# A change to a kernel

A Trainium2 kernel in raw Bass. Each change is traced through the code before it is run; then its result is given, and at the end why.

## The inputs

The reference program's inputs, by name, type and shape:

~~~text
L0_attn_x: float32 [8, 1024, 256]
L0_attn_w_attn: float32 [256, 768]
L0_attn_w_proj: float32 [256, 256]
L0_ffn_router_weight: float32 [64, 256]
L0_ffn_expert_bias: float32 [64]
L0_ffn_w1: float32 [64, 256, 128]
L0_ffn_w2: float32 [64, 128, 256]
L0_ffn_sw1: float32 [512, 256]
L0_ffn_sw2: float32 [256, 512]
L1_attn_W_qkv: float32 [256, 768]
L1_attn_b_qkv: float32 [768]
L1_attn_W_out: float32 [256, 256]
L1_attn_b_out: float32 [256]
L1_ffn_router_w: float32 [256, 8]
L1_ffn_router_bias: float32 []
L1_ffn_gate_w: float32 [8, 256, 128]
L1_ffn_up_w: float32 [8, 256, 128]
L1_ffn_down_w: float32 [8, 128, 256]
L1_ffn_s_gate_w: float32 [256, 512]
L1_ffn_s_up_w: float32 [256, 512]
L1_ffn_s_down_w: float32 [512, 256]
~~~

## The kernel

This version passes the check below. Parts that the changes do not touch are left out, as marked.

~~~python
import concourse.bass as bass
from concourse import mybir
from contextlib import ExitStack
fp32 = mybir.dt.float32
f32r = mybir.dt.float32r
bf16 = mybir.dt.bfloat16
u32 = mybir.dt.uint32
i32 = mybir.dt.int32
ALU = mybir.AluOpType
ACT = mybir.ActivationFunctionType
AX = mybir.AxisListType
B, T, C = 8, 1024, 256
N = B * T
NH, HD = 16, 16
P = 128
KC = C // P
BLK = 512
TPB = BLK // P
# ... lines 19 to 23 left out
E0, K0, F0, SF0 = 64, 6, 128, 512
CAP = 2 * ((512 * K0 + E0 - 1) // E0)
E1, K1, F1, SF1 = 8, 4, 128, 512
XW = C + E0
EPS = 1e-5
def take(eng, *pairs):
    for sem, n in pairs:
        eng.sem_inc(sem, -n)
class Phase:
    def __init__(self, nc, name):
        self.nc, self.name, self.ctx, self.sems = nc, name, ExitStack(), []
    def sb(self, name, shape, dt=fp32):
        return self.ctx.enter_context(self.nc.sbuf_tensor(f"{self.name}_{name}", shape, dt))
    def ps(self, name, shape, dt=fp32):
        return self.ctx.enter_context(self.nc.psum_tensor(f"{self.name}_{name}", shape, dt))
    def sem(self, name):
        self.sems.append(self.nc.alloc_semaphore(f"{self.name}_{name}"))
        return self.sems[-1]
# ... lines 42 to 47 left out
def phase_qkv(nc, x_d, w_d, qh_d, ql_d, kh_d, kl_d, v_d):
    with Phase(nc, "qkv") as ph:
# ... lines 50 to 52 left out
        ident = ph.sb("ident", [P, P])
# ... lines 54 to 60 left out
        xh = ph.sb("xh", [P, KC, BLK], f32r)
        xl = ph.sb("xl", [P, KC, BLK], f32r)
# ... lines 63 to 68 left out
        w_loaded = ph.sem("w_loaded")
# ... lines 70 to 78 left out
        xt_ready = ph.sem("xt_ready")
# ... lines 80 to 89 left out
        stored = [ph.sem(f"stored{j}") for j in range(2)]
# ... lines 91 to 95 left out
        with nc.Block() as block:
            @block.sync
            def _(e):
                e.dma_start(wf[:], w_d).then_inc(w_loaded, 16)
                def load(b, j):
                    e.dma_start(x[:, j], x_v[b, j]).then_inc(x_loaded[j], 16)
                def store(b, j):
                    for c in range(4):
                        e.wait_ge(qkl_ready, c + 1)
                        e.sem_inc(qk_free, 1)
                    for d, s, c in ((qh_d, oh, 0), (kh_d, oh, 2), (ql_d, ol, 0), (kl_d, ol, 2)):
                        e.dma_start(rows(d)[b, j], s[:, j, c:c + 2].bitcast(fp32)).then_inc(stored[j], 16)
                    e.wait_ge(v_out, 2)
                    e.sem_inc(v_free, 1)
                    for t in range(TPB):
                        e.dma_start(v_v[b, j, t], vo[:, j, t].rearrange("p (g h) d -> p g (h d)", g=NG)
                                    ).then_inc(stored[j], 16)
                    take(e, (qkl_ready, 4), (v_out, 2))
# ... lines 114 to 190 left out
            def _(e):
# ... lines 192 to 194 left out
                with e.Fori(0, 2 * B):
# ... lines 196 to 209 left out
                    for t in range(TPB):
# ... lines 211 to 216 left out
                        if t == TPB - 1:
                            i.then_inc(xhl_free, 1)
                            e.drain().then_inc(v_ready, 1)
                    take(e, (xn_ready, TPB), (xhl_ready, 1), (qk_free, 4), (v_free, 1))
def phase_softmax_attention(nc, qh_d, ql_d, kh_d, kl_d, v_d, o_d):
    G = B * NG
    NBUF = 3
# ... lines 224 to 226 left out
    with Phase(nc, "att") as ph:
# ... lines 228 to 263 left out
        LOOPS = (G - 4) // NBUF
# ... lines 265 to 282 left out
        def shares():
            order = list(range(MEND, len(steps))) + list(range(MEND))
            load = [keys(q, h) * len(heads) + 96 for q, h, heads in pieces]
# ... lines 286 to 305 left out
        with nc.Block() as block:
            @block.sync
            def _(e):
                def maxima_row(j):
                    return qs[SR:SR + 1, j].bitcast(fp32).rearrange("o h (k p) -> o (h k) p", p=P)
                def load(g, j):
                    for name, dst, parts in (("qh", qs, (0, 1)), ("ql", qs, (2, 3)),
                                             ("kh", ks, (0, 2)), ("kl", ks, (1, 3))):
                        for r in parts:
                            e.dma_start(dst[r * HD:(r + 1) * HD, j].bitcast(fp32), src_rows[name][g]
                                        ).then_inc(stack_loaded[j], 16)
                    e.dma_start(vs[:, j], v_rows[g]).then_inc(stack_loaded[j], 16)
                    e.dma_start(maxima_row(j), zero[:]).then_inc(stack_loaded[j], 16)
# ... lines 319 to 371 left out
            def _(e):
# ... lines 373 to 382 left out
                with e.Fori(0, G):
# ... lines 384 to 388 left out
                    e.drain().then_inc(pieces_done, 1)
# ... lines 390 to 395 left out
            def _(e):
                def maxima():
                    e.wait_ge(maxt_ready, 1)
                    e.activation(nmt[:], e_ps[0:32, 0, 1, BLK - P:BLK], ACT.Copy, scale=-1.0).then_inc(nmt_ready, 1)
                    take(e, (maxt_ready, 1))
                def outputs(h, products_done):
                    e.wait_ge(pv_done, products_done)
                    e.wait_ge(ot_stored[h], 16)
                    e.activation(ot[:, h], o_ps[:], ACT.Copy).then_inc(ot_ready, 1)
# ... lines 405 to 433 left out
            def _(e):
# ... lines 435 to 478 left out
                def group(j, first, more, more2):
# ... lines 480 to 482 left out
                    for s in range(len(steps)):
                        exponentials(s, first)
# ... lines 485 to 493 left out
                        if s % 2 and not (first and s < 2 * LAG):
# ... lines 495 to 513 left out
                with e.Fori(0, LOOPS):
                    for j in range(NBUF):
                        group((j + 1) % NBUF, False, True, True)
                for g in range(NBUF * LOOPS + 1, G):
                    group(g % NBUF, False, g + 1 < G, g + 2 < G)
                for s in range(2):
                    exponentials(s, False)
                for u in range(-LAG, 0):
                    products(G % NBUF, u)
class Chain:
    def __init__(self, eng, sem):
        self.eng, self.sem, self.n = eng, sem, 0
    def __call__(self, ins):
        ins.then_inc(self.sem, 1)
        self.n += 1
        self.eng.wait_ge(self.sem, self.n)
# ... lines 530 to 536 stand in the diff
    step(e.affine_select(out=ident[:], in_=ident[:], compare_op=ALU.not_equal, fill=1.0, base=0,
                         pattern=[[-1, ident.shape[0]]], channel_multiplier=1))
def split_weights(e, step, wf, wh, wl):
    step(e.tensor_copy(wh[:], wf[:]))
    step(e.tensor_tensor(wl[:], wf[:], wh[:].bitcast(fp32), ALU.subtract))
def parts3(ah, al, bh, bl):
    return ((ah, bh), (ah, bl), (al, bh))
def product(e, out, lhs, rhs, n_k, first=True, last=True, **kw):
    terms = [(a(k), b(k)) for k in range(n_k) for a, b in parts3(lhs[0], lhs[1], rhs[0], rhs[1])]
    for n, (a, b) in enumerate(terms):
        i = e.matmul(out, a, b, start=first and n == 0, stop=last and n == len(terms) - 1, **kw)
    return i
def variance(e, step, src, st, mv, ve, var_ready):
# ... lines 550 to 555 left out
    e.tensor_scalar(ve[:], mv[:, :, 1], EPS, None, ALU.add).then_inc(var_ready, 1)
def scaling(e, mv, rs, nmr, rstd_ready, signal):
    e.wait_ge(rstd_ready, 1)
    e.scalar_tensor_tensor(nmr[:], mv[:, :, 0], -1.0, rs[:], ALU.mult, ALU.mult).then_inc(signal, 1)
    take(e, (rstd_ready, 1))
def pipeline(e, stages):
    last = 2 * B - 1
    def blocks(n):
        return [((n - s) // 2, (n - s) % 2) if 0 <= n - s <= last else None for s in range(4)]
    for n in (0, 1, 2, 3):
        stages(*blocks(n))
    with e.Fori(2, B) as i:
        stages((i, 0), (i - 1, 1), (i - 1, 0), (i - 2, 1))
        stages((i, 1), (i, 0), (i - 1, 1), (i - 1, 0))
    for n in (last + 1, last + 2, last + 3):
        stages(*blocks(n))
def phase_project_route(nc, layer, o_d, x_d, wp_d, rw_d, rb_d, yb_d, xo_d, xh_d, xl_d, xg_d, rt_d):
    E, K, NB = (E0, K0, E0) if layer == 0 else (E1, K1, 1)
    with Phase(nc, f"prj{layer}") as ph:
# ... lines 575 to 578 left out
        ident = ph.sb("ident", [P, P])
# ... lines 580 to 594 left out
        xn = ph.sb("xn", [P, 2, TPB, XW])
        xh = ph.sb("xh", [P, 2, KC, BLK], f32r)
        xl = ph.sb("xl", [P, 2, KC, BLK], f32r)
        sc = ph.sb("sc", [P, TPB, E])
        sb = ph.sb("sb", [P, TPB, E + 8 - K])
# ... lines 600 to 605 left out
        o_ps = ph.ps("o_ps", [P, 2, NG, P])
        t_ps = ph.ps("t_ps", [P, KC, BLK])
        y_ps = ph.ps("y_ps", [P, TPB, C])
        l_ps = ph.ps("l_ps", [P, TPB, E])
# ... lines 610 to 618 left out
        w_loaded = ph.sem("w_loaded")
# ... lines 620 to 630 left out
        y_ready = ph.sem("y_ready")
        y_free = ph.sem("y_free")
# ... lines 633 to 660 left out
        with nc.Block() as block:
            @block.sync
            def _(e):
# ... lines 664 to 667 left out
                def stages(a, b, c, d, loads=True):
# ... lines 669 to 673 left out
                    if d is not None:
                        if layer == 0:
                            e.wait_ge(weights_ready, 1)
                            e.dma_start(tiles(xg_d[0:N])[d[0], d[1]], xn[:, d[1]]).then_inc(r_stored[d[1]], 16)
# ... lines 678 to 681 left out
                    if c is not None:
# ... lines 683 to 685 left out
                        e.dma_start(turned(xh_d)[c[0], j], xh[:, j].bitcast(fp32)).then_inc(x_stored[j], 16)
                        e.dma_start(turned(xl_d)[c[0], j], xl[:, j].bitcast(fp32)).then_inc(x_stored[j], 16)
# ... lines 688 to 691 left out
                e.dma_start(wf[:, :, 0:C], wp_d).then_inc(w_loaded, 16)
                e.dma_start(wf[:, :, C:C + E], rw_d).then_inc(w_loaded, 16)
                e.dma_start(rbias[:], rb_d.rearrange("(o n) -> o n", o=1).broadcast_to((P, NB))).then_inc(w_loaded, 16)
                if layer == 1:
                    e.dma_start(ybias[:], yb_d.rearrange("(o n) -> o n", o=1).broadcast_to((P, C))
                                ).then_inc(w_loaded, 16)
# ... lines 698 to 731 left out
            def _(e):
                step = Chain(e, dve_chain)
                e.wait_ge(w_loaded, 48 if layer == 0 else 64)
# ... lines 735 to 739 left out
                def residual(j):
                    e.wait_ge(x_loaded[j], 16)
                    e.wait_ge(yn_ready, 1)
                    e.sem_inc(y_free, 1)
# ... lines 744 to 746 left out
                def projected():
                    e.wait_ge(y_ready, 1)
# ... lines 749 to 800 left out
                def stages(a, b, c, d):
# ... lines 802 to 815 left out
                    if a is not None:
                        e.wait_ge(ah_ready, 1)
                        e.tensor_tensor(al[:], t_ps[:], ah[:].bitcast(fp32), ALU.subtract).then_inc(al_ready, 1)
# ... lines 819 to 827 left out
            def _(e):
# ... lines 829 to 831 left out
                def stages(a, b, c, d):
# ... lines 833 to 858 left out
                    if a is not None:
                        e.wait_ge(att_turned, 1)
                        e.activation(ah[:], t_ps[:], ACT.Copy).then_inc(ah_ready, 1)
                        take(e, (att_turned, 1))
                    if c is not None:
                        e.wait_ge(xn_turned, 1)
                        e.activation(xh[:, c[1]], t_ps[:], ACT.Copy).then_inc(xh_ready, 1)
                        take(e, (xn_turned, 1))
                    if d is not None:
                        e.wait_ge(choice_turned, 1)
                        e.activation(rt[:, d[1]], r_ps[:], ACT.Copy).then_inc(rt_ready, 1)
# ... lines 870 to 875 left out
            def _(e):
                e.wait_ge(pe_consts, 2)
                e.sem_inc(y_free, 1)
                def turn(src, ready):
                    for t in range(TPB):
                        e.wait_ge(ready, t + 1)
                        for k in range(KC):
                            i = e.transpose(t_ps[:, k, t * P:(t + 1) * P], src[:, t, k * P:(k + 1) * P], ident[:])
                    return i
                def stages(a, b, c, d):
                    if b is not None:
                        e.wait_ge(al_ready, 1)
                        e.wait_ge(y_free, 1)
                        for t in range(TPB):
                            cols = slice(t * P, (t + 1) * P)
                            i = product(e, y_ps[:, t], (lambda k: ah[:, k, cols], lambda k: al[:, k, cols]),
                                        (lambda k: wh[:, k, 0:C], lambda k: wl[:, k, 0:C]), KC)
                        i.then_inc(y_ready, 1)
                        take(e, (al_ready, 1), (y_free, 1))
                    if a is not None:
                        e.wait_ge(o_loaded[a[1]], 16)
                        for t in range(TPB):
                            if t >= 2:
                                e.wait_ge(att_ready, t - 1)
                            for g in range(NG):
                                i = e.transpose(o_ps[:, t % 2, g], o[:, a[1], g, t * P:(t + 1) * P], ident[:])
                            i.then_inc(o_turned, 1)
                        take(e, (o_loaded[a[1]], 16))
                    if d is not None:
                        e.wait_ge(xhl_relayed, 1)
                        for t in range(TPB):
                            cols = slice(t * P, (t + 1) * P)
                            i = product(e, l_ps[:, t], (lambda k: xh[:, d[1], k, cols], lambda k: xl[:, d[1], k, cols]),
# ... lines 909 to 911 left out
                    if a is not None:
                        turn(att, att_ready).then_inc(att_turned, 1)
                        e.sem_inc(o_free, 1)
                        take(e, (att_ready, TPB))
                    if c is not None:
                        if a is not None:
                            e.wait_ge(al_ready, 1)
                        turn(xn[:, c[1]], xn_ready).then_inc(xn_turned, 1)
                        take(e, (xn_ready, TPB))
                    if d is not None:
                        e.wait_ge(choice_ready, 1)
                        for t in range(TPB):
                            i = e.transpose(r_ps[:, t * P:(t + 1) * P], mask[:, t], ident[:])
                        i.then_inc(choice_turned, 1)
                        take(e, (choice_ready, 1))
                pipeline(e, stages)
DUMMY = CAP
def phase_shared_and_slots(nc, xh_d, xl_d, s1_d, s2_d, mt_d, acc0_d, acc1_d, xg_d, slots):
    HALF = N // 2
    ROUNDS = CAP // 8
    with Phase(nc, "shf") as ph:
        w1f = ph.sb("w1f", [P, KC, SF0])
        w1h = ph.sb("w1h", [P, KC, SF0], f32r)
        w1l = ph.sb("w1l", [P, KC, SF0], f32r)
        NF = SF0 // P
        w2f = ph.sb("w2f", [P, NF, C])
        w2h = ph.sb("w2h", [P, NF, C], f32r)
        w2l = ph.sb("w2l", [P, NF, C], f32r)
# ... lines 940 to 947 stand in the diff
        early = ph.sb("early", [P, HALF])
        val = ph.sb("val", [P, CAP])
        both = ph.sb("both", [E0, 2, CAP])
        first = ph.sb("first", [E0, CAP])
        slot_no = ph.sb("slot_no", [E0, CAP])
        ident = ph.sb("ident", [P, P])
        h_ps = ph.ps("h_ps", [P, NF, BLK])
        y_ps = ph.ps("y_ps", [P, TPB, C])
        i_ps = ph.ps("i_ps", [CAP, E0])
        w_loaded = ph.sem("w_loaded")
        w_split = ph.sem("w_split")
        pool_chain = ph.sem("pool_chain")
        dve_chain = ph.sem("dve_chain")
        loaded = [ph.sem(f"loaded{j}") for j in range(2)]
# ... lines 962 to 965 left out
        moved = ph.sem("moved")
        local_ready = ph.sem("local_ready")
        list_ready = ph.sem("list_ready")
        list_turned = ph.sem("list_turned")
        h_ready = ph.sem("h_ready")
        h_free = ph.sem("h_free")
        hg_ready = ph.sem("hg_ready")
        gelu_done = ph.sem("gelu_done")
        hl_ready = ph.sem("hl_ready")
        y_ready = ph.sem("y_ready")
        out_ready = ph.sem("out_ready")
        y_free = ph.sem("y_free")
        stored = [ph.sem(f"stored{j}") for j in range(2)]
# ... lines 979 to 982 left out
        acc1_v = acc1_d[0:N].rearrange("(n p r) c -> n p (r c)", p=P, r=ZR)
        with nc.Block() as block:
            @block.sync
            def _(e):
                def load(b, j):
                    e.dma_start(xh[:, j].bitcast(fp32), turned(xh_d)[b, j]).then_inc(loaded[j], 16)
                    e.dma_start(xl[:, j].bitcast(fp32), turned(xl_d)[b, j]).then_inc(loaded[j], 16)
                def store(b, j):
                    e.wait_ge(out_ready, 1)
                    e.sem_inc(y_free, 1)
                    e.dma_start(acc0_v[b, j], out[:, j]).then_inc(stored[j], 16)
                    take(e, (out_ready, 1))
                e.dma_start(w1f[:], s1_d).then_inc(w_loaded, 16)
# ... lines 996 to 1005 stand in the diff
            def _(e):
                step = Chain(e, pool_chain)
                identity(e, step, ident)
                step(e.memset(zero[:], 0.0))
                e.sem_inc(zeros_ready, 1)
                step(e.iota(early[:], [[-1, HALF]], base=HALF, channel_multiplier=0,
                            allow_small_or_imprecise_dtypes=True))
                e.sem_inc(iotas_ready, 1)
                step(e.iota(slot_no[:], [[1, CAP]], base=0, channel_multiplier=0,
                            allow_small_or_imprecise_dtypes=True))
                e.sem_inc(iotas_ready, 1)
                step.close()
# ... lines 1018 to 1024 stand in the diff
                step = Chain(e, dve_chain)
                e.wait_ge(w_loaded, 32)
                split_weights(e, step, w1f, w1h, w1l)
                split_weights(e, step, w2f, w2h, w2l)
                e.sem_inc(w_split, 1)
                e.wait_ge(choice_loaded, 32)
                e.wait_ge(iotas_ready, 2)
                step(e.tensor_tensor(key[:], key[:], early[:], ALU.mult))
                def largest(dst, src):
                    for r in range(ROUNDS):
                        step(e.max(dst[:, 8 * r:8 * r + 8], src))
                        step(e.match_replace(src, dst[:, 8 * r:8 * r + 8], src, -1.0))
                largest(val[:], key[:])
                step(e.tensor_scalar(first[:], val[0:E0], 0.0, float(HALF), ALU.is_gt, ALU.mult))
                step(e.tensor_scalar(val[:], val[:], 0.0, None, ALU.max))
                step(e.tensor_tensor(both[:, 0], val[0:E0], first[:], ALU.add))
                e.sem_inc(local_ready, 1)
                e.wait_ge(moved, 16)
                largest(first[:], both[:].rearrange("e h c -> e (h c)"))
                step(e.tensor_scalar(first[:], first[:], 0.0, None, ALU.max))
                step(e.tensor_scalar(both[:, 0], first[:], 0.0, None, ALU.is_equal))
                step(e.tensor_tensor(both[:, 0], both[:, 0], slot_no[:], ALU.mult))
                step(e.tensor_scalar(first[:], first[:], -1.0, float(N), ALU.mult, ALU.add))
                e.tensor_tensor(first[:], first[:], both[:, 0], ALU.add).then_inc(list_ready, 1)
                e.wait_ge(list_turned, 1)
                step(e.tensor_copy(slots[:], i_ps[:]))
            @block.scalar
            def _(e):
                for h in range(2):
                    e.dma_start(key[h * E0:(h + 1) * E0], mt_d[:, h * HALF:(h + 1) * HALF]).then_inc(choice_loaded, 16)
                e.wait_ge(zeros_ready, 1)
                for n in range(N // (P * ZR)):
                    e.dma_start(acc1_v[n], zero[:]).then_inc(zeros_stored, 16)
                for d in (acc0_d, acc1_d):
                    e.dma_start(d[N:N + DUMMY], zero[0:DUMMY, 0:C]).then_inc(zeros_stored, 16)
# ... lines 1060 to 1212 stand in the diff
    step.settle()
    for t in range(TPB):
        e.bn_aggr(mv[:, t], st[:, t])
    step.settle()
    e.tensor_scalar(ve[:], mv[:, :, 1], EPS, None, ALU.add).then_inc(var_ready, 1)
    e.wait_ge(rstd_ready, 1)
    e.scalar_tensor_tensor(nmr[:], mv[:, :, 0], -1.0, rs[:], ALU.mult, ALU.mult).then_inc(signal, 1)
    take(e, (rstd_ready, 1))
def phase_linear_qkv(nc, x1_d, acc0_d, acc1_d, w_d, bqk_d, bv_d, x2_d, fq_d, fqh_d, fql_d, fkh_d, fkl_d, fkt_d, v_d):
    FE = 1e-4
    with Phase(nc, "lqk") as ph:
        wf = ph.sb("wf", [P, KC, 3 * C])
        wh = ph.sb("wh", [P, KC, 3 * C], f32r)
        wl = ph.sb("wl", [P, KC, 3 * C], f32r)
# ... lines 1227 to 1229 left out
        ident = ph.sb("ident", [P, P])
# ... lines 1231 to 1240 left out
        xh = ph.sb("xh", [P, KC, BLK], f32r)
        xl = ph.sb("xl", [P, KC, BLK], f32r)
# ... lines 1243 to 1249 left out
        t_ps = ph.ps("t_ps", [P, 2, BLK])
        qk = ph.ps("qk", [P, 4, BLK])
        vp = ph.ps("vp", [P, TPB, C])
        w_loaded = ph.sem("w_loaded")
# ... lines 1254 to 1258 left out
        loaded = [ph.sem(f"loaded{j}") for j in range(2)]
# ... lines 1260 to 1281 left out
        stored = ph.sem("stored")
# ... lines 1283 to 1289 left out
        with nc.Block() as block:
            @block.sync
            def _(e):
                def load(b, j):
                    e.dma_start(a0[:, j], tiles(acc0_d[0:N])[b, j]).then_inc(loaded[j], 16)
                    e.dma_start(a1[:, j], tiles(acc1_d[0:N])[b, j]).then_inc(loaded[j], 16)
                    e.dma_start(x1[:, j], tiles(x1_d)[b, j]).then_inc(loaded[j], 16)
                def store(b, j):
                    e.wait_ge(phi_ready, 4)
                    e.sem_inc(phi_relayed, 1)
                    e.dma_start(tiles(x2_d)[b, j], x1[:, j]).then_inc(stored, 16)
                    e.dma_start(turned(fq_d)[b, j], phi[:, 0:2]).then_inc(stored, 16)
                    e.wait_ge(vo_ready, 1)
                    for f in range(2):
                        for t in range(TPB):
                            e.dma_start(v_v[b, j, f, t], vo[:, t, 8 * f:8 * f + 8].rearrange("p h d -> p (h d)")
                                        ).then_inc(stored, 16)
                    e.wait_ge(ol_ready, 4)
                    for d, s, c in ((fqh_d, oh, 0), (fkh_d, oh, 2), (fql_d, ol, 0), (fkl_d, ol, 2)):
                        e.dma_start(turned(d)[b, j], s[:, c:c + 2].bitcast(fp32)).then_inc(stored, 16)
                    e.wait_ge(kt_ready, 1)
                    for f in range(2):
                        e.dma_start(kt_v[b, j, f], kt[:, f]).then_inc(stored, 16)
                    take(e, (phi_ready, 4), (vo_ready, 1), (ol_ready, 4), (kt_ready, 1))
                e.dma_start(wf[:], w_d).then_inc(w_loaded, 16)
                e.dma_start(bqk[:], bqk_d).then_inc(w_loaded, 16)
                e.dma_start(bv[:], bv_d.rearrange("(o n) -> o n", o=1).broadcast_to((P, C))).then_inc(w_loaded, 16)
# ... lines 1317 to 1327 left out
            def _(e):
# ... lines 1329 to 1335 left out
                with e.Fori(0, B):
                    for j in range(2):
                        e.wait_ge(loaded[j], 48)
                        e.tensor_tensor(a0[:, j], a0[:, j], a1[:, j], ALU.add).then_inc(sum_ready, 1)
# ... lines 1340 to 1349 left out
            def _(e):
                step = Chain(e, dve_chain)
                e.wait_ge(w_loaded, 48)
# ... lines 1353 to 1360 left out
                with e.Fori(0, B):
                    for j in range(2):
# ... lines 1363 to 1368 left out
                        e.tensor_tensor(xl[:], t_ps[:], xh[:].bitcast(fp32), ALU.subtract).then_inc(xl_ready, 1)
                        for c in range(4):
# ... lines 1371 to 1374 left out
                            e.drain().then_inc(drained, 1)
                        e.wait_ge(v_ready, 1)
                        e.tensor_tensor(vo[:, :, :, 0:HD].rearrange("p t h d -> p t h d"),
                                        vp[:].rearrange("p t (h d) -> p t h d", d=HD),
                                        bv[:].rearrange("p (h d) -> p h d", d=HD).unsqueeze(1)
                                        .broadcast_to((P, TPB, NH, HD)), ALU.add).then_inc(vo_ready, 1)
# ... lines 1381 to 1383 left out
            def _(e):
                e.wait_ge(bias_ready, 1)
                e.sem_inc(stored, STORES)
                with e.Fori(0, B):
                    for j in range(2):
# ... lines 1389 to 1398 left out
                        e.activation(xh[:], t_ps[:], ACT.Copy).then_inc(xh_ready, 1)
                        e.wait_ge(stored, STORES)
                        e.sem_inc(loads_due, 1)
                        for c in range(4):
# ... lines 1403 to 1406 left out
                            if c:
                                e.wait_ge(drained, c)
                                e.activation(oh[:, c - 1], phi[:, c - 1], ACT.Copy).then_inc(oh_ready, 1)
                        e.wait_ge(drained, 4)
                        e.activation(oh[:, 3], phi[:, 3], ACT.Copy).then_inc(oh_ready, 1)
# ... lines 1412 to 1416 left out
                e.wait_ge(stored, STORES)
            @block.tensor
            def _(e):
                e.wait_ge(pe_consts, 2)
                with e.Fori(0, 2 * B):
# ... lines 1422 to 1427 left out
                    for c in range(4):
                        cols = slice(c * P, (c + 1) * P)
                        product(e, qk[:, c], (lambda k: wh[:, k, cols], lambda k: wl[:, k, cols]),
                                (lambda k: xh[:, k], lambda k: xl[:, k]), KC).then_inc(qk_ready, 1)
                    for t in range(TPB):
                        cols = slice(t * P, (t + 1) * P)
# ... lines 1434 to 1442 left out
def phase_linear_attention(nc, fq_d, fqh_d, fql_d, fkh_d, fkl_d, fkt_d, v_d, o_d):
    G, F = 2 * B, 8
    NBUF = 2
    with Phase(nc, "lin") as ph:
# ... lines 1447 to 1464 left out
        loaded = [ph.sem(f"loaded{j}") for j in range(NBUF)]
# ... lines 1466 to 1480 left out
        with nc.Block() as block:
            @block.sync
            def _(e):
                def load(g, j):
                    for dst, name in ((qx[0], "fqh"), (qx[1], "fql")):
                        for h in range(F):
                            e.dma_start(dst[h * HD:(h + 1) * HD, j, h].bitcast(fp32),
                                        rows[name][g, h * HD:(h + 1) * HD]).then_inc(loaded[j], 16)
                    e.dma_start(kk[0][:, j].bitcast(fp32), rows["fkh"][g]).then_inc(loaded[j], 16)
                    e.dma_start(kk[1][:, j].bitcast(fp32), rows["fkl"][g]).then_inc(loaded[j], 16)
                    e.dma_start(fq[:, j], rows["fq"][g]).then_inc(loaded[j], 16)
                    e.dma_start(kt[:, j], kt_rows[g]).then_inc(loaded[j], 16)
                    e.dma_start(vs[:, j], v_rows[g]).then_inc(loaded[j], 16)
# ... lines 1494 to 1556 left out
            def _(e):
                def chunk_scores(j, c):
                    cols = slice(c * P, (c + 1) * P)
# ... lines 1560 to 1565 left out
                def chunk_outputs(j, c):
                    cols = slice(c * P, (c + 1) * P)
# ... lines 1568 to 1595 left out
def phase_gated_ffn(nc, xh_d, xl_d, x3_d, wt_d, weights, out_d):
    NCH = E1 + SF1 // P
    gw_d, sgw_d, uw_d, suw_d, dw_d, sdw_d = weights
    with Phase(nc, "ffn") as ph:
# ... lines 1600 to 1603 left out
        xh = ph.sb("xh", [P, 2, KC, BLK], f32r)
        xl = ph.sb("xl", [P, 2, KC, BLK], f32r)
# ... lines 1606 to 1609 left out
        hh = ph.sb("hh", [P, 3, BLK], f32r)
        hl = ph.sb("hl", [P, 3, BLK], f32r)
# ... lines 1612 to 1619 left out
        y_ps = ph.ps("y_ps", [P, 2, TPB, C])
# ... lines 1621 to 1626 left out
        w_loaded = [ph.sem(f"w_loaded{j}") for j in range(2)]
# ... lines 1628 to 1632 left out
        hl_ready = ph.sem("hl_ready")
        gu_free = ph.sem("gu_free")
        y_ready = ph.sem("y_ready")
# ... lines 1636 to 1639 left out
        out_ready = ph.sem("out_ready")
        stored = [ph.sem(f"stored{j}") for j in range(2)]
# ... lines 1642 to 1648 left out
        with nc.Block() as block:
            @block.sync
            def _(e):
                def load(b, j):
                    e.dma_start(xh[:, j].bitcast(fp32), turned(xh_d)[b, j]).then_inc(x_loaded[j], 16)
                    e.dma_start(xl[:, j].bitcast(fp32), turned(xl_d)[b, j]).then_inc(x_loaded[j], 16)
                    e.dma_start(wt[:, j], wt_rows[b, j].unsqueeze(0).broadcast_to((P, E1, BLK))
                                ).then_inc(w_loaded[j], 16)
                    e.dma_start(x3[:, j], tiles(x3_d)[b, j]).then_inc(w_loaded[j], 16)
                def store(b, j):
                    e.wait_ge(out_ready, 1)
                    e.dma_start(tiles(out_d)[b, j], yn[:, j]).then_inc(stored[j], 16)
                    take(e, (out_ready, 1))
# ... lines 1662 to 1683 left out
            def _(e):
# ... lines 1685 to 1701 left out
                def hidden(j, prev):
                    e.wait_ge(w_loaded[j], 32)
                    for c in range(NCH):
                        e.wait_ge(gate_ready, c + 1)
                        e.wait_ge(u_ready, c + 1)
                        product_ = e.tensor_tensor(hid[:, c % 2], gate[:, c % 2], u_ps[:, c % 2], ALU.mult)
                        if c < E1:
                            step(product_)
                            e.sem_inc(gu_free, 1)
                            e.tensor_tensor(hid[:, c % 2], hid[:, c % 2], wt[:, j, c], ALU.mult).then_inc(hid_ready, 1)
                        else:
                            product_.then_inc(hid_ready, 1)
                        e.wait_ge(hh_ready, c + 1)
                        if c >= E1:
                            e.sem_inc(gu_free, 1)
                        e.tensor_tensor(hl[:, c % 3], hid[:, c % 2], hh[:, c % 3].bitcast(fp32), ALU.subtract
                                        ).then_inc(hl_ready, 1)
                        if prev and c in (2, 3, 6):
                            result(1 - j, (2, 3, 6).index(c))
                    take(e, (w_loaded[j], 32), (gate_ready, NCH), (u_ready, NCH), (hh_ready, NCH))
                    step.close()
# ... lines 1723 to 1731 left out
            def _(e):
# ... lines 1733 to 1745 left out
                def hidden(j, prev):
                    for c in range(NCH):
                        e.wait_ge(g_ready, c + 1)
                        e.activation(gate[:, c % 2], g_ps[:, c % 2], ACT.Silu).then_inc(gate_ready, 1)
                        e.wait_ge(hid_ready, c + 1)
                        e.activation(hh[:, c % 3], hid[:, c % 2], ACT.Copy).then_inc(hh_ready, 1)
                        if prev and c == 4:
                            normalise(1 - j)
                    take(e, (g_ready, NCH), (hid_ready, NCH))
# ... lines 1755 to 1763 left out
            def _(e):
                def gate_up(j, c):
                    e.wait_ge(gu_free, c + 1)
                    cols = slice(c * P, (c + 1) * P)
# ... lines 1768 to 1770 left out
                def down_product(j, c, wait):
                    e.wait_ge(hl_ready, wait)
                    for t in range(TPB):
                        cols = slice(t * P, (t + 1) * P)
                        i = product(e, y_ps[:, j, t], (lambda _: hh[:, c % 3, cols], lambda _: hl[:, c % 3, cols]),
                                    (lambda _: down(wh[2])[:, c], lambda _: down(wl[2])[:, c]), 1,
                                    first=c == 0 and t % 2 == 0, last=c == NCH - 1, skip_group_check=True)
# ... lines 1778 to 1799 left out
def build(nc, x, w_attn, w_proj, router0, bias0, w1, w2, sw1, sw2, w_qkv, bqk, bv, w_out, b_out, router1, bias1,
# ... lines 1801 to 1825 left out
    with nc.sbuf_tensor("slots", [CAP, E0], i32) as slots:
# ... lines 1827 to 1873 left out
~~~

## The check

Each version is built for the chip and then run in the instruction-level simulator with its race detector on. The run must end, and the outputs must be finite and agree with the reference within bounds. A version can fail by a data race, a semaphore race, a deadlock, NaN or inf, wrong values, a read of memory that it has not written, or a refusal by the build. The simulator fills memory that was never written with NaN and refuses most reads of bytes that still belong to an earlier tile.

## Change 1, to the kernel above

~~~diff
--- before.py
+++ after.py
@@ -530,7 +530,8 @@
     def settle(self):
         self(self.eng.drain())
     def close(self):
-        take(self.eng, (self.sem, self.n))
+        if self.n:
+            take(self.eng, (self.sem, self.n))
         self.n = 0
 def identity(e, step, ident):
     step(e.memset(ident[:], 0.0))
@@ -940,8 +941,8 @@
         xh = ph.sb("xh", [P, 2, KC, BLK], f32r)
         xl = ph.sb("xl", [P, 2, KC, BLK], f32r)
         hg = ph.sb("hg", [P, 2, NF, BLK])
-        hh = ph.sb("hh", [P, NF, BLK], f32r)
-        hl = ph.sb("hl", [P, NF, BLK], f32r)
+        hh = ph.sb("hh", [P, 2, NF, BLK], f32r)
+        hl = ph.sb("hl", [P, 2, NF, BLK], f32r)
         out = ph.sb("out", [P, 2, TPB, C])
         zero = ph.sb("zero", [P, 2048])
         key = ph.sb("key", [P, HALF])
@@ -996,10 +997,16 @@
                 e.dma_start(w2f[:], s2_d).then_inc(w_loaded, 16)
                 for j in range(2):
                     load(0, j)
-                with e.Fori(0, B - 1) as b:
-                    for j in range(2):
-                        store(b, j)
-                        load(b + 1, j)
+                def blocks(first, last):
+                    with e.Fori(first, last) as b:
+                        for j in range(2):
+                            store(b, j)
+                            load(b + 1, j)
+                MOVE = B - 2
+                blocks(0, MOVE)
+                e.wait_ge(local_ready, 1)
+                e.dma_start(both[:, 1], val[E0:P]).then_inc(moved, 16)
+                blocks(MOVE, B - 1)
                 for j in range(2):
                     store(B - 1, j)
             @block.gpsimd
@@ -1018,7 +1025,8 @@
                 with e.Fori(0, B):
                     for j in range(2):
                         e.wait_ge(hg_ready, 1)
-                        e.tensor_tensor(hl[:], hg[:, j], hh[:].bitcast(fp32), ALU.subtract).then_inc(hl_ready, 1)
+                        e.tensor_tensor(hl[:, j], hg[:, j], hh[:, j].bitcast(fp32), ALU.subtract
+                                        ).then_inc(hl_ready, 1)
                         take(e, (hg_ready, 1))
             @block.vector
             def _(e):
@@ -1060,153 +1068,188 @@
                 e.dma_start(xg_d[N:N + DUMMY], zero[0:DUMMY, 0:XW]).then_inc(zeros_stored, 16)
                 for j in range(2):
                     e.sem_inc(stored[j], 16)
-                with e.Fori(0, B):
-                    for j in range(2):
-                        for f in range(NF):
-                            e.wait_ge(h_ready, f + 1)
-                            i = e.activation(hg[:, j, f], h_ps[:, f], ACT.Gelu_apprx_tanh)
-                            i.then_inc(h_free, 1)
-                        e.drain().then_inc(gelu_done, 1)
-                        e.wait_ge(gelu_done, 1)
-                        e.activation(hh[:], hg[:, j], ACT.Copy).then_inc(hg_ready, 1)
-                        e.wait_ge(stored[j], 16)
-                        e.wait_ge(y_ready, 1)
-                        e.activation(out[:, j], y_ps[:], ACT.Copy).then_inc(out_ready, 1)
-                        take(e, (h_ready, NF), (gelu_done, 1), (stored[j], 16), (y_ready, 1))
+                def hidden(j):
+                    for f in range(NF):
+                        e.wait_ge(h_ready, f + 1)
+                        e.activation(hg[:, j, f], h_ps[:, f], ACT.Gelu_apprx_tanh).then_inc(h_free, 1)
+                    e.drain().then_inc(gelu_done, 1)
+                    e.wait_ge(gelu_done, 1)
+                    e.activation(hh[:, j], hg[:, j], ACT.Copy).then_inc(hg_ready, 1)
+                    take(e, (h_ready, NF), (gelu_done, 1))
+                def output(j):
+                    e.wait_ge(stored[j], 16)
+                    e.wait_ge(y_ready, 1)
+                    e.activation(out[:, j], y_ps[:], ACT.Copy).then_inc(out_ready, 1)
+                    take(e, (stored[j], 16), (y_ready, 1))
+                hidden(0)
+                hidden(1)
+                output(0)
+                with e.Fori(1, B):
+                    for j in range(2):
+                        hidden(j)
+                        output(1 - j)
+                output(1)
                 for j in range(2):
                     e.wait_ge(stored[j], 16)
                 e.wait_ge(zeros_stored, 16 * (N // (P * ZR) + 3))
-                e.wait_ge(local_ready, 1)
-                e.dma_start(both[:, 1], val[E0:P]).then_inc(moved, 16)
             @block.tensor
             def _(e):
+                def hidden(j):
+                    e.wait_ge(loaded[j], 32)
+                    for f in range(NF):
+                        e.wait_ge(h_free, f + 1)
+                        cols = slice(f * P, (f + 1) * P)
+                        product(e, h_ps[:, f], (lambda k: w1h[:, k, cols], lambda k: w1l[:, k, cols]),
+                                (lambda k: xh[:, j, k], lambda k: xl[:, j, k]), KC).then_inc(h_ready, 1)
+                    take(e, (loaded[j], 32), (h_free, NF))
+                def output(j):
+                    e.wait_ge(hl_ready, 1)
+                    e.wait_ge(y_free, 1)
+                    for t in range(TPB):
+                        cols = slice(t * P, (t + 1) * P)
+                        i = product(e, y_ps[:, t], (lambda k: hh[:, j, k, cols], lambda k: hl[:, j, k, cols]),
+                                    (lambda k: w2h[:, k], lambda k: w2l[:, k]), NF)
+                    i.then_inc(y_ready, 1)
+                    take(e, (hl_ready, 1), (y_free, 1))
                 e.sem_inc(h_free, NF)
                 e.sem_inc(y_free, 1)
                 e.wait_ge(w_split, 1)
-                with e.Fori(0, B):
-                    for j in range(2):
-                        e.wait_ge(loaded[j], 32)
-                        for f in range(NF):
-                            e.wait_ge(h_free, f + 1)
-                            cols = slice(f * P, (f + 1) * P)
-                            product(e, h_ps[:, f], (lambda k: w1h[:, k, cols], lambda k: w1l[:, k, cols]),
-                                    (lambda k: xh[:, j, k], lambda k: xl[:, j, k]), KC).then_inc(h_ready, 1)
-                        e.wait_ge(hl_ready, 1)
-                        e.wait_ge(y_free, 1)
-                        for t in range(TPB):
-                            cols = slice(t * P, (t + 1) * P)
-                            i = product(e, y_ps[:, t], (lambda k: hh[:, k, cols], lambda k: hl[:, k, cols]),
-                                        (lambda k: w2h[:, k], lambda k: w2l[:, k]), NF)
-                            if t == TPB - 1:
-                                i.then_inc(y_ready, 1)
-                        take(e, (loaded[j], 32), (h_free, NF), (hl_ready, 1), (y_free, 1))
+                hidden(0)
+                hidden(1)
+                output(0)
+                with e.Fori(1, B):
+                    for j in range(2):
+                        hidden(j)
+                        output(1 - j)
+                output(1)
                 e.wait_ge(list_ready, 1)
                 e.transpose(i_ps[:], first[:], ident[0:E0, 0:E0]).then_inc(list_turned, 1)
 def phase_experts(nc, slots, xg_d, w1_d, w2_d, acc0_d, acc1_d):
+    PAIRS = E0 // 2
+    SETS = 3
+    NW = 2 * SETS
+    LOOPS = (PAIRS - 2) // SETS
+    assert 1 + LOOPS * SETS + 1 == PAIRS
     with Phase(nc, "exp") as ph:
-        NBUF = 2
-        cur = [ph.sb(f"cur{j}", [CAP, 1], i32) for j in range(NBUF)]
-        xs = ph.sb("xs", [CAP, NBUF, XW])
-        xt = ph.sb("xt", [P, NBUF, KC, CAP])
-        w1 = ph.sb("w1", [P, NBUF, KC, F0])
-        w2 = ph.sb("w2", [P, NBUF, C])
-        h = ph.sb("h", [P, NBUF, CAP])
-        y = ph.sb("y", [CAP, NBUF, C])
+        cur = [ph.sb(f"cur{j}", [CAP, 1], i32) for j in range(NW)]
+        xs = ph.sb("xs", [CAP, NW, XW])
+        xt = ph.sb("xt", [P, 2, KC, CAP])
+        w1 = ph.sb("w1", [P, NW, KC, F0])
+        w2 = ph.sb("w2", [P, NW, C])
+        h = ph.sb("h", [P, 2, CAP])
+        y = ph.sb("y", [CAP, NW, C])
         ident = ph.sb("ident", [P, P])
-        t_ps = ph.ps("t_ps", [P, NBUF, BLK])
-        h_ps = ph.ps("h_ps", [P, NBUF, BLK])
-        y_ps = ph.ps("y_ps", [CAP, NBUF, BLK])
+        t_ps = ph.ps("t_ps", [P, 2, BLK])
+        h_ps = ph.ps("h_ps", [P, 2, BLK])
+        y_ps = ph.ps("y_ps", [CAP, 2, BLK])
         pool_chain = ph.sem("pool_chain")
         ident_ready = ph.sem("ident_ready")
-        w_loaded = [ph.sem(f"w_loaded{j}") for j in range(NBUF)]
+        w_loaded = [ph.sem(f"w_loaded{j}") for j in range(NW)]
         w_free = ph.sem("w_free")
-        gathered = [ph.sem(f"gathered{j}") for j in range(NBUF)]
+        gathered = [ph.sem(f"gathered{j}") for j in range(NW)]
         x_turned = ph.sem("x_turned")
         xt_ready = ph.sem("xt_ready")
         h_ready = ph.sem("h_ready")
         gelu_ready = ph.sem("gelu_ready")
         y_ready = ph.sem("y_ready")
         out_ready = ph.sem("out_ready")
-        added = [ph.sem(f"added{j}") for j in range(NBUF)]
-        xs_free = ph.sem("xs_free")
+        added = [ph.sem(f"added{j}") for j in range(2)]
         accs = (acc0_d, acc1_d)
+        def pairs(e, pair):
+            pair(0, 0, 0)
+            with e.Fori(0, LOOPS) as i:
+                for n in range(1, SETS + 1):
+                    pair(i * SETS + n, n % SETS, i + n // SETS)
+            pair(PAIRS - 1, (PAIRS - 1) % SETS, (PAIRS - 1) // SETS)
         with nc.Block() as block:
             @block.sync
             def _(e):
-                e.sem_inc(w_free, NBUF)
-                with e.Fori(0, E0 // NBUF) as i:
-                    for j in range(NBUF):
-                        e.wait_ge(w_free, 1)
-                        e.dma_start(w1[:, j], w1_d.rearrange("(i j) (k p) f -> i j p k f", j=NBUF, p=P)[i, j]
-                                    ).then_inc(w_loaded[j], 16)
-                        e.dma_start(w2[:, j], w2_d.rearrange("(i j) p c -> i j p c", j=NBUF)[i, j]
-                                    ).then_inc(w_loaded[j], 16)
-                        take(e, (w_free, 1))
+                def load(expert, buf):
+                    e.wait_ge(w_free, 1)
+                    e.dma_start(w1[:, buf], w1_d.rearrange("e (k p) f -> e p k f", p=P)[expert]
+                                ).then_inc(w_loaded[buf], 16)
+                    e.dma_start(w2[:, buf], w2_d[expert]).then_inc(w_loaded[buf], 16)
+                    take(e, (w_free, 1))
+                e.sem_inc(w_free, NW)
+                with e.Fori(0, E0 // NW) as i:
+                    for j in range(NW):
+                        load(i * NW + j, j)
+                for j in range(E0 % NW):
+                    load(E0 // NW * NW + j, j)
             @block.gpsimd
             def _(e):
                 step = Chain(e, pool_chain)
                 identity(e, step, ident)
                 e.sem_inc(ident_ready, 1)
-                step.close()
-                e.sem_inc(xs_free, NBUF)
-                with e.Fori(0, E0 // NBUF) as i:
-                    for j in range(NBUF):
-                        e.wait_ge(xs_free, j + 1)
-                        e.wait_ge(added[j], i * 16)
-                        step(e.tensor_copy(cur[j][:], slots[:, bass.ds(i * NBUF + j, 1)]))
-                        e.indirect_dma_start(xs[:, j], None, xg_d, bass.IndirectOffsetOnAxis(ap=cur[j][:], axis=0)
-                                             ).then_inc(gathered[j], 16)
+                def gather(n, s):
+                    for j in range(2):
+                        step(e.tensor_copy(cur[2 * s + j][:], slots[:, bass.ds(n * 2 + j, 1)]))
+                    for j in range(2):
+                        b = 2 * s + j
+                        e.indirect_dma_start(xs[:, b], None, xg_d, bass.IndirectOffsetOnAxis(ap=cur[b][:], axis=0)
+                                             ).then_inc(gathered[b], 16)
+                def pair(n, s, turn):
+                    if not (isinstance(n, int) and n == PAIRS - 1):
+                        gather(n + 1, (s + 1) % SETS)
+                    for j in range(2):
+                        b = 2 * s + j
+                        e.wait_ge(out_ready, 1)
+                        if not (isinstance(n, int) and n == 0):
+                            e.wait_ge(added[j], n * 16)
+                        take(e, (out_ready, 1))
+                        e.indirect_dma_start(accs[j], bass.IndirectOffsetOnAxis(ap=cur[b][:], axis=0), y[:, b], None,
+                                             compute_op=ALU.add).then_inc(added[j], 16)
                     step.close()
-                    take(e, (xs_free, NBUF))
-                    for j in range(NBUF):
-                        e.wait_ge(out_ready, j + 1)
-                        e.indirect_dma_start(accs[j], bass.IndirectOffsetOnAxis(ap=cur[j][:], axis=0), y[:, j], None,
-                                             compute_op=ALU.add).then_inc(added[j], 16)
-                    take(e, (out_ready, NBUF))
-                for j in range(NBUF):
-                    e.wait_ge(added[j], 16 * (E0 // NBUF))
+                gather(0, 0)
+                pairs(e, pair)
+                for j in range(2):
+                    e.wait_ge(added[j], 16 * PAIRS)
             @block.vector
             def _(e):
-                with e.Fori(0, E0 // NBUF) as i:
-                    for j in range(NBUF):
+                def pair(n, s, turn):
+                    for j in range(2):
                         e.wait_ge(x_turned, j + 1)
                         e.tensor_copy(xt[:, j], t_ps[:, j, 0:KC * CAP].rearrange("p (k c) -> p k c", k=KC)
                                       ).then_inc(xt_ready, 1)
-                    for j in range(NBUF):
+                    for j in range(2):
                         e.wait_ge(y_ready, j + 1)
-                        e.tensor_scalar(y[:, j], y_ps[:, j, 0:C], xs[:, j, bass.ds(i * NBUF + j + C, 1)], None,
-                                        ALU.mult).then_inc(out_ready, 1)
-                    take(e, (x_turned, NBUF), (y_ready, NBUF))
-                    e.drain()
-                    e.sem_inc(xs_free, NBUF)
+                        e.tensor_scalar(y[:, 2 * s + j], y_ps[:, j, 0:C], xs[:, 2 * s + j, bass.ds(n * 2 + j + C, 1)],
+                                        None, ALU.mult).then_inc(out_ready, 1)
+                    take(e, (x_turned, 2), (y_ready, 2))
+                pairs(e, pair)
             @block.scalar
             def _(e):
-                with e.Fori(0, E0 // NBUF):
-                    for j in range(NBUF):
+                def pair(n, s, turn):
+                    for j in range(2):
                         e.wait_ge(h_ready, j + 1)
                         e.activation(h[:, j], h_ps[:, j, 0:CAP], ACT.Gelu_apprx_tanh).then_inc(gelu_ready, 1)
-                    take(e, (h_ready, NBUF))
+                    take(e, (h_ready, 2))
+                pairs(e, pair)
             @block.tensor
             def _(e):
+                def pair(n, s, turn):
+                    for j in range(2):
+                        e.wait_ge(gathered[2 * s + j], turn * 16 + 16)
+                        for k in range(KC):
+                            i = e.transpose(t_ps[:, j, k * CAP:(k + 1) * CAP], xs[:, 2 * s + j, k * P:(k + 1) * P],
+                                            ident[0:CAP, 0:CAP])
+                        i.then_inc(x_turned, 1)
+                    for j in range(2):
+                        b = 2 * s + j
+                        e.wait_ge(xt_ready, j + 1)
+                        e.wait_ge(w_loaded[b], 32)
+                        for k in range(KC):
+                            i = e.matmul(h_ps[:, j, 0:CAP], w1[:, b, k], xt[:, j, k], start=k == 0, stop=k == KC - 1)
+                        i.then_inc(h_ready, 1)
+                    for j in range(2):
+                        b = 2 * s + j
+                        e.wait_ge(gelu_ready, j + 1)
+                        e.matmul(y_ps[:, j, 0:C], h[:, j], w2[:, b], start=True, stop=True).then_inc(y_ready, 1)
+                        take(e, (w_loaded[b], 32))
+                    take(e, (xt_ready, 2), (gelu_ready, 2))
+                    e.drain().then_inc(w_free, 2)
                 e.wait_ge(ident_ready, 1)
-                with e.Fori(0, E0 // NBUF) as i:
-                    for j in range(NBUF):
-                        e.wait_ge(gathered[j], i * 16 + 16)
-                        for k in range(KC):
-                            n = e.transpose(t_ps[:, j, k * CAP:(k + 1) * CAP], xs[:, j, k * P:(k + 1) * P],
-                                            ident[0:CAP, 0:CAP])
-                        n.then_inc(x_turned, 1)
-                    for j in range(NBUF):
-                        e.wait_ge(xt_ready, j + 1)
-                        e.wait_ge(w_loaded[j], 32)
-                        for k in range(KC):
-                            n = e.matmul(h_ps[:, j, 0:CAP], w1[:, j, k], xt[:, j, k], start=k == 0, stop=k == KC - 1)
-                        n.then_inc(h_ready, 1)
-                    for j in range(NBUF):
-                        e.wait_ge(gelu_ready, j + 1)
-                        e.matmul(y_ps[:, j, 0:C], h[:, j], w2[:, j], start=True, stop=True).then_inc(y_ready, 1)
-                    take(e, (xt_ready, NBUF), (gelu_ready, NBUF), (w_loaded[0], 32), (w_loaded[1], 32))
-                    e.drain().then_inc(w_free, NBUF)
+                pairs(e, pair)
 def normaliser(e, step, src, st, mv, ve, rs, nmr, var_ready, rstd_ready, signal):
     for t in range(TPB):
         e.bn_stats(st[:, t], src[:, t])
~~~

### Trace

1. The hunks in order.
- `Chain.close` takes only when `self.n` is nonzero.
- `hh`, `hl` in `shf` gain a dimension of 2.
- Sync in `shf` splits its loop at `MOVE = B - 2` and issues the `val` to `both[:, 1]` DMA there, incrementing `moved`.
- Pool writes `hl[:, j]`.
- Scalar and PE in `shf` become `hidden`/`output`, skewed by one block; the move leaves scalar.
- `phase_experts`: six weight, `xs`, `cur` and `y` buffers, 32 pairs over 3 sets, gather one pair ahead; `xs_free` and the DVE drain go.

2. Space in `shf`. Per partition: weights 24 KiB, `xh`+`xl` 16, `hg` 16, `hh`+`hl` 32, `out` 8, `zero` 8, `key`+`early` 32, small tiles under 3. The total is about 139 KiB, far from 208. PSUM: `h_ps` 4 banks, `y_ps` 2, `i_ps` 1, unchanged.

3. Trip counts in `shf`. Scalar and PE: 2 + 7·2 = 16 `hidden`, and 1 + 14 + 1 = 16 `output`, with j running 0, 1, 0, ... 1. Sync stores 12 + 2 + 2 = 16 and loads 2 + 14 = 16. Pool runs 16. All agree.

4. Does the skew overwrite `hh[:, j]` or `hl[:, j]` under PE? Block 2 writes `hh[:, 0]` after scalar's `output(0)` of block 0, which has `e.wait_ge(y_ready, 1)`, set by the last matmul reading `hh[:, 0]` and `hl[:, 0]`. The Trainium skill states that matmuls complete in program order. Pool writes `hl[:, 0]` for block 2 only after scalar's `hg_ready`. `hg[:, 0]` is rewritten after the same wait, and Pool's read preceded `hl_ready`, on which PE's output waited. Closed for a middle block likewise.

5. Do the counters survive running ahead? PE `hidden(1)`, f=0 needs `h_free` >= 1 after a take of 4: initial 4 plus scalar's count minus 4, so scalar's first gelu. `h_ready` can stand at 5 while scalar waits for 2, but PE alone raises it, in order; after scalar's take of 4, one remains for block 1. `hg_ready` and `hl_ready` can reach 2; each has one incrementing engine and consumers take 1 each, so the first wait is met by the first increment. No wait is met by the wrong block.

6. Could PE and sync block each other? `hidden` for block 2 needs `loaded[0]` = 32 from the load after `store(0, 0)`, which needs `out_ready` of block 0; PE issued `output(0)` before. That load overwrites `xh[:, 0]` after block 0's PE reads and take. `y_free` is raised by sync after `out_ready`, so block 1's output follows the copy of `y_ps`. No cycle.

7. The moved DMA: sync waits `local_ready` after 12 stores. The vector reaches it after `w_loaded`, `choice_loaded` and `iotas_ready`, none depending on later stores. `val` was written through `step`, which waits for completion. `both[:, 1]` is first read after `e.wait_ge(moved, 16)`; before that the vector touches only `both[:, 0]`. Closed.

8. Experts indexing: LOOPS = 30 // 3 = 10 and 1 + 30 + 1 = 32. In the loop, pair 3i+n has set n%3 and turn i+n//3: pairs 1, 2, 3 have sets 1, 2, 0 and turns 0, 0, 1; pair 30 has set 0, turn 10; pair 31 has set 1, turn 10. `gathered` for pair 31 is awaited at 176, its eleventh gather. The last gather reads slots 62 and 63. Loads put expert e in buffer e%6 (60 in the loop, then 4), equal to 2s+j.

9. The chain: before pair 0, `identity` plus `gather(0, 0)` give n = 4; pair 0's gather makes 6, and `close` takes 6. Each looped pair has 2 and takes 2. Pair 31 has no step, and the new `if` skips the empty take. `ident_ready` does follow both waited steps.

10. Is `cur` or `xs` overwritten while used? `gather(n+1)` reuses pair n-2's set. Pool's pair n-1 had waited `added[j]` >= (n-1)·16, so scatter n-2 is done with `cur` and `y`. It also waited `out_ready` for pair n-1, later than the DVE's read of `xs` for n-2, and PE's transposes precede that. For n = 2: set 0 is regathered after `added` >= 16. Each `added[j]` has one scatter in flight, so 16s do not mix, as the skill warns they could. Scatters into each accumulator are thereby serial, and the final wait of 512 matches 32.

11. Is `y[:, b]` rewritten before its scatter ends? Pair 3 writes set 0. Its gather is issued after pair 1's wait for scatter 0, and the DVE reaches it through `gathered`, PE and `y_ready`. Closed.

12. With `xs_free` and the drain gone, what holds PE's pair n+1 off `y_ps` while the DVE reads pair n? PE's `y_ps` matmul waits `gelu_ready`, hence `h_ready`, hence PE's `xt_ready` wait for n+1. That increment sits on a `tensor_copy` the DVE issues after both `tensor_scalar` reads. The skill gives VectorE as a strict FIFO, with the next op normally not starting until the pipe empties; it does note that an unheld op may start earlier. The copy completing ahead of two prior scalings is not supported by that, and a whole gelu and two matmuls lie between. This is the thinnest order.

13. Other PSUM and SBUF reuse: `t_ps` is rewritten after PE's own `xt_ready` waits; `h_ps` after `gelu_ready`; `xt` and `h` after x_turned and h_ready of the next pair, behind PE's drain. Each j has its own bank. Takes: `x_turned` may reach 4, but the vector has already passed both waits of that pair. Closed.

14. Weights: six credits from sync, two per pair from PE's drain. Load 6 needs pair 0's credits, and by then buffers 0 and 1 are read and `w_loaded` taken. PE's credits may come while sync still spends its own, which cannot let a load pass early, since buffers are freed in load order.

15. No fault was found. The riskiest access is PE's rewrite of `y_ps[:, j]`, held by `e.wait_ge(xt_ready, j + 1)` through the DVE's order, with the seldom-ordered `w_free` credits next. The forecast is a pass.

Verdict before the run: it passes the check (chance of passing: 77 in 100).

### Result

The version passed the check.

## Why change 1 passed

A near version failed with a semaphore race:

~~~text
SemaphoreRace: PE (I-6234) waits for semaphore $109 exp_gathered0 >= 16, which can be met by Pool (I-5924) (incremented it to 16) and also by Pool (I-5934) (incremented it to 32): on hardware the wait may pass after either.
~~~

From that version to this one (the hunks that bear on the fault; 3 others are left out):

~~~diff
--- before.py
+++ after.py
@@ -1146,5 +1147,5 @@
         w_loaded = [ph.sem(f"w_loaded{j}") for j in range(NW)]
         w_free = ph.sem("w_free")
-        gathered = [ph.sem(f"gathered{j}") for j in range(2)]
+        gathered = [ph.sem(f"gathered{j}") for j in range(NW)]
         x_turned = ph.sem("x_turned")
         xt_ready = ph.sem("xt_ready")
@@ -1156,9 +1157,9 @@
         accs = (acc0_d, acc1_d)
         def pairs(e, pair):
-            pair(0, 0)
+            pair(0, 0, 0)
             with e.Fori(0, LOOPS) as i:
-                for q in range(SETS):
-                    pair(i * SETS + q + 1, (q + 1) % SETS)
-            pair(PAIRS - 1, (PAIRS - 1) % SETS)
+                for n in range(1, SETS + 1):
+                    pair(i * SETS + n, n % SETS, i + n // SETS)
+            pair(PAIRS - 1, (PAIRS - 1) % SETS, (PAIRS - 1) // SETS)
         with nc.Block() as block:
             @block.sync
@@ -1187,16 +1188,16 @@
                         b = 2 * s + j
                         e.indirect_dma_start(xs[:, b], None, xg_d, bass.IndirectOffsetOnAxis(ap=cur[b][:], axis=0)
-                                             ).then_inc(gathered[j], 16)
-                def pair(n, s):
+                                             ).then_inc(gathered[b], 16)
+                def pair(n, s, turn):
                     if not (isinstance(n, int) and n == PAIRS - 1):
                         gather(n + 1, (s + 1) % SETS)
                     for j in range(2):
                         b = 2 * s + j
-                        e.wait_ge(out_ready, j + 1)
+                        e.wait_ge(out_ready, 1)
                         if not (isinstance(n, int) and n == 0):
                             e.wait_ge(added[j], n * 16)
+                        take(e, (out_ready, 1))
                         e.indirect_dma_start(accs[j], bass.IndirectOffsetOnAxis(ap=cur[b][:], axis=0), y[:, b], None,
                                              compute_op=ALU.add).then_inc(added[j], 16)
-                    take(e, (out_ready, 2))
                     step.close()
                 gather(0, 0)
@@ -1227,7 +1228,7 @@
             @block.tensor
             def _(e):
-                def pair(n, s):
-                    for j in range(2):
-                        e.wait_ge(gathered[j], n * 16 + 16)
+                def pair(n, s, turn):
+                    for j in range(2):
+                        e.wait_ge(gathered[2 * s + j], turn * 16 + 16)
                         for k in range(KC):
                             i = e.transpose(t_ps[:, j, k * CAP:(k + 1) * CAP], xs[:, 2 * s + j, k * P:(k + 1) * P],
~~~

The easiest place to break is the gather that runs one pair ahead. Pool's `pair(0, 0, 0)` issues `gather(1, 1)` while PE may still be waiting for the gather of pair 0.

In the near version both gathers for j = 0 raised `gathered[j]`, so PE's wait for 16 raced. The message names `exp_gathered0 >= 16`, Pool I-5924 (to 16) and I-5934 (to 32). Those are likely the j = 0 gathers of pairs 0 and 1. The rule comes from the message: a wait must not be one that two unordered increments can meet. The Trainium skill's DMA page gives the chip reason: engines finish independently, so two DMAs in flight on one semaphore can fill a count before the first has landed.

Here `gathered = [ph.sem(f"gathered{j}") for j in range(NW)]` and `.then_inc(gathered[b], 16)` give each of six buffers its own count, and PE waits `turn * 16 + 16`. The next increment of the same semaphore is gather n + 3, issued in Pool's pair n + 2. Before it, Pool's pair n + 1 passed `e.wait_ge(out_ready, 1)`, which follows PE's wait for pair n. So one gather per semaphore is outstanding. The simulator pass does not settle the chip's behaviour.

The trace in hindsight. Step 10 came nearest: its order of regathers behind `out_ready` and `added[j]` also keeps one gather per semaphore outstanding. The trace applied the mixing warning only to `added`, and step 8 checked only the `gathered` values (176 at pair 31, an eleventh gather, is right). So the risk shown by the near version was not named, and step 15 ranked `y_ps` first.

Step 5 is false in "after scalar's take of 4, one remains for block 1": after four gelus PE can have raised `h_ready` to 8, so zero to four can remain. The order argument there still holds.

The result settles, for the simulator, the doubts over `y_ps` in step 12 and the `w_free` credits in step 14.

To carry over. When a change issues a gather ahead of the consumer's wait for the previous one, check that the two increment different semaphores or that the later one is ordered after the earlier one's completion, and that the next DMA on each semaphore is ordered after the wait for its last one or after that last one's completion.
